# A change to a kernel

A Trainium2 kernel in raw Bass. Each change is traced through the code before it is run; then its result is given, and at the end why.

## The inputs

From the reference program:

~~~python
kernel_name = 'mk_adj_ffn_d2_adj_r2_7f5fae'
~~~

The reference program's inputs, by name, type and shape:

~~~text
x: float32 [4096, 128]
adj: float32 [4096, 4096]
L0_gnn_W: float32 [128, 128]
L0_gnn_B: float32 [128]
L0_ffn_W_ih: float32 [512, 128]
L0_ffn_W_hh: float32 [512, 128]
L0_ffn_b_ih: float32 [512]
L0_ffn_b_hh: float32 [512]
L0_ffn_W_lin: float32 [2, 128]
L0_ffn_b_lin: float32 [2]
L0_ffn_fw_att: float32 [1, 128]
L0_ffn_bw_att: float32 [1, 128]
L1_gnn_neigh_W: float32 [128, 128]
L1_gnn_lin_W: float32 [128, 256]
L1_ffn_ln1_w: float32 [128]
L1_ffn_ln2_w: float32 [128]
L1_ffn_wq: float32 [128, 128]
L1_ffn_wk: float32 [64, 128]
L1_ffn_wv: float32 [64, 128]
L1_ffn_wo: float32 [128, 128]
L1_ffn_router_w: float32 [8, 128]
L1_ffn_w1: float32 [8, 341, 128]
L1_ffn_w2: float32 [8, 128, 341]
L1_ffn_w3: float32 [8, 341, 128]
~~~

## The kernel

This version passes the check below. Parts that the changes do not touch are left out, as marked.

~~~python
import concourse.bass as bass
from concourse import mybir
from contextlib import ExitStack
import numpy as np
F32 = mybir.dt.float32
BF16 = mybir.dt.bfloat16
F16 = mybir.dt.float16
I32 = mybir.dt.int32
ACT = mybir.ActivationFunctionType
ALU = mybir.AluOpType
AX = mybir.AxisListType
RMAX = bass.bass_isa.ReduceOp.max
P = 128
N = 4096
NT = N // P
G = 512
NG = N // G
TPG = G // P
NHEAD, NKV, HD = 4, 2, 32
# ... lines 20 to 25 left out
    def __init__(self, eng, sem, start=0):
        self.eng, self.sem, self.start, self.n = eng, sem, start, 0
# ... lines 28 to 44 left out
    def sb(self, name, shape, dt=F32):
        return self.stack.enter_context(self.nc.sbuf_tensor(f"{self.name}_{name}", shape, dt))
    def ps(self, name, shape, dt=F32):
        return self.stack.enter_context(self.nc.psum_tensor(f"{self.name}_{name}", shape, dt))
    def sem(self, name):
        s = self.nc.alloc_semaphore(f"{self.name}_{name}")
        Phase.used.append(s)
        return s
# ... lines 53 to 86 left out
def normalise(nc, name, T, src, dst, dst_t, rms_weight=None, eps=1e-5, tiles=NT):
    with Phase(nc, name) as ph:
# ... lines 89 to 99 left out
        def _(dve):
# ... lines 101 to 107 left out
            if rms_weight is None:
                nc.vector.tensor_scalar(var[:, :], mv[:, :, 1], eps, None, ALU.add).then_inc(var_ready, 1)
            else:
                s.done(nc.vector.tensor_tensor(tmp[:, :], mv[:, :, 0], mv[:, :, 0], ALU.mult))
                nc.vector.scalar_tensor_tensor(out=var[:, :], in0=mv[:, :, 1], scalar=eps, in1=tmp[:, :],
                                               op0=ALU.add, op1=ALU.add).then_inc(var_ready, 1)
# ... lines 114 to 120 left out
            for t in range(tiles):
                if rms_weight is None:
                    nc.vector.tensor_scalar(dst[:, t, :], src[:, t, :], mv[:, t, 0:1], inv[:, t:t + 1],
                                            ALU.subtract, ALU.mult).then_inc(rows_ready, 1)
# ... lines 125 to 138 left out
        def _(act):
            act.wait_ge(var_ready, 1)
            nc.scalar.activation(root[:, :], var[:, :], ACT.Sqrt).then_inc(root_ready, 1)
            for g in range(tiles // TPG if dst_t is not None else 0):
                act.wait_ge(transposed, g + 1)
                nc.scalar.copy(dst_t[:, g * G:(g + 1) * G], tp[g % 2][:, :]).then_inc(copied, 1)
def load(nc, name, *pairs):
    with Phase(nc, f"load_{name}") as ph:
# ... lines 147 to 149 left out
        def _(sp):
            for dst, src in pairs:
                sp.dma_start(dst, src).then_inc(loaded, 16)
            sp.wait_ge(loaded, 16 * len(pairs))
# ... lines 154 to 183 left out
def neighbour_product(nc, T):
    SB = 4
    NP = NT // SB
    NR = 4
    with Phase(nc, "gnn") as ph:
# ... lines 189 to 198 left out
        units = [(g, p) for g in range(NG) for p in range(NP)]
# ... lines 200 to 230 left out
        def _(act):
            for g in range(NG):
                act.wait_ge(multiplied, (g + 1) * NP)
                nc.scalar.copy(T.agg_t[:, g * G:(g + 1) * G], acc[g % 2][:, :]).then_inc(copied, 1)
        @block.vector
        def _(dve):
            for u, (g, p) in enumerate(units):
                dve.wait_ge(loaded[u % NR], 16 * (u // NR + 1))
                if p == 0:
                    if g >= 2:
                        dve.wait_ge(counted, g - 1)
                    nc.vector.tensor_tensor(dsum[g % 2][:, :, :, :], ring[:, u % NR, :, 0:2, :],
                                            ring[:, u % NR, :, 2:4, :], ALU.add).then_inc(ring_added, 1)
                else:
# ... lines 245 to 248 left out
                    nc.vector.tensor_tensor(pair[:, :, :, :], ring[:, u % NR, :, 0:2, :],
                                            ring[:, u % NR, :, 2:4, :], ALU.add).then_inc(ring_added, 1)
                    dve.wait_ge(ring_added, u + 1)
                    nc.vector.tensor_tensor(dsum[g % 2][:, :, :, :], dsum[g % 2][:, :, :, :], pair[:, :, :, :],
                                            ALU.add).then_inc(summed, 1)
# ... lines 254 to 264 left out
def lstm(nc, T):
# ... lines 266 to 270 left out
    with Phase(nc, "lstm") as ph:
# ... lines 272 to 285 left out
        scale = ph.sb("scale", [P, 2])
# ... lines 287 to 297 left out
        row = ph.sb("row", [P, P])
# ... lines 299 to 328 left out
        def _(pe):
# ... lines 330 to 335 left out
            def step(n):
                t, i = divmod(n, P)
                def part(w, g, k):
# ... lines 339 to 350 left out
                part(0, 2, 1).then_inc(gates_ready, 1)
                part(0, 3, 1).then_inc(gate_o_ready, 1)
# ... lines 353 to 381 left out
        def _(act):
# ... lines 383 to 386 left out
            def step(n):
                t, i = divmod(n, P)
                act.wait_ge(gates_ready, n + 1)
                nc.scalar.activation(tanhs[:, 0:3], gates[t % 2][:, i, :], ACT.Tanh,
                                     scale=unscale).then_inc(tanhs_ready, 1)
                act.wait_ge(gate_o_ready, n + 1)
                nc.scalar.activation(tanh_o[:, :], gate_o[t % 2][:, i:i + 1], ACT.Tanh,
                                     scale=unscale).then_inc(tanh_o_ready, 1)
                act.wait_ge(c_ready, n + 1)
                nc.scalar.activation(tanh_c, c_twice, ACT.Tanh, scale=0.5).then_inc(tanh_c_ready, 1)
# ... lines 397 to 404 left out
            def beside(v):
# ... lines 406 to 418 left out
                if q is not None and r in (7, 12):
# ... lines 420 to 422 left out
                    nc.scalar.activation(sens[:, q % 2, c], sens[:, q % 2, c], ACT.Exp, scale=-2.0).then_inc(sens_ready, 1)
                t = tile_at(v, 12, 0)
                if t is not None:
                    act.wait_ge(transposed, t + 1)
                    nc.scalar.copy(T.xn_t[:, t * P:(t + 1) * P], tp[:, :]).then_inc(xt_ready, 1)
# ... lines 428 to 434 left out
        def _(dve):
            s = Steps(dve, chain)
            s.mark(nc.vector.tensor_tensor(T.bias_rows[:, 0, :], T.bias_rows[:, 0, :], T.bias_rows[:, 1, :], ALU.add))
            s.sync()
            for g, src in enumerate(GATES):
                cols = slice(src * P, (src + 1) * P)
# ... lines 441 to 445 left out
            nc.vector.tensor_reduce(largest[:, 0:1], wtmp[:, :, :], AX.XY, ALU.max,
                                    apply_absolute_value=True).then_inc(largest_ready, 1)
            dve.wait_ge(largest_of_all, 1)
            s.done(nc.vector.tensor_scalar(scale[:, 0:1].bitcast(I32), largest[:, 1:2].bitcast(I32), 0x7F800000, None,
                                           ALU.bitwise_and))
            s.done(nc.vector.tensor_scalar(scale[:, 0:1], scale[:, 0:1], 2.0 ** -20, None, ALU.max))
            nc.vector.tensor_scalar(scale[:, 1:2], scale[:, 0:1], 2.0 ** -13, None, ALU.mult).then_inc(scale_ready, 1)
            dve.wait_ge(scale_ready, 1)
            s.done(nc.vector.reciprocal(scale[:, 0:1], scale[:, 1:2]))
            for w in (win, bias, wtmp):
                s.mark(nc.vector.tensor_scalar(w[:, :, :], w[:, :, :], scale[:, 0:1], None, ALU.mult))
            s.sync()
            s.done(nc.vector.tensor_copy(wrec[:, 0, :, :], wtmp[:, :, :]))
            s.done(nc.vector.tensor_tensor(wrec[:, 1, :, :], wtmp[:, :, :], wrec[:, 0, :, :], ALU.subtract))
# ... lines 460 to 463 left out
            def step(n):
                dve.wait_ge(tanhs_ready, n + 1)
                dve.wait_ge(c_kept, n + 1)
                nc.vector.scalar_tensor_tensor(out=terms[:, :], in0=tanhs[:, 0:2], scalar=1.0, in1=tanhs[:, 2:4],
                                               op0=ALU.add, op1=ALU.mult, accum_out=c_twice).then_inc(c_ready, 1)
                dve.wait_ge(tanh_c_ready, n + 1)
                dve.wait_ge(tanh_o_ready, n + 1)
                nc.vector.scalar_tensor_tensor(out=h_parts[:, n % NH, 0:1], in0=tanh_o[:, :], scalar=1.0,
                                               in1=tanh_c, op0=ALU.add, op1=ALU.mult).then_inc(high_ready, 1)
                nc.vector.scalar_tensor_tensor(out=T.hid_t[:, n:n + 1], in0=tanh_o[:, :], scalar=1.0,
                                               in1=tanh_c, op0=ALU.add, op1=ALU.mult).then_inc(full_ready, 1)
                dve.wait_ge(full_ready, n + 1)
                dve.wait_ge(high_ready, n + 2)
                nc.vector.tensor_tensor(h_parts[:, n % NH, 1:2], T.hid_t[:, n:n + 1], h_parts[:, n % NH, 0:1],
                                        ALU.subtract).then_inc(low_ready, 1)
                dve.wait_ge(c_ready, n + 1)
                nc.vector.tensor_scalar(tanhs[:, 3:4], c_twice, 0.5, None, ALU.mult).then_inc(c_kept, 1)
            def beside(v):
                r = v % PERIOD
                q = quad_at(v, 0)
                if q is not None and r < NPIECE:
                    c = slice(r * PIECE, min((r + 1) * PIECE, G)) if r != NPIECE - 1 else slice(r * PIECE, G)
# ... lines 486 to 490 left out
                if q is not None and NPIECE <= r < NPIECE + QUAD:
                    j = r - NPIECE
                    c = slice(j * P, (j + 1) * P)
# ... lines 494 to 500 left out
                if t is not None:
                    dve.wait_ge(multiplied, (t + 1) * NT)
                    nc.vector.tensor_tensor(T.x[:, t, :], T.x[:, t, :], acc[t % 2][:, :], ALU.add).then_inc(x_added, 1)
# ... lines 504 to 514 left out
                if t is not None:
# ... lines 516 to 518 left out
                    nc.vector.tensor_scalar(var[:, :], mv[:, 1:2], 1e-5, None, ALU.add).then_inc(var_ready, 1)
# ... lines 520 to 525 left out
                if t is not None:
                    dve.wait_ge(shifted_ready, t + 1)
                    nc.vector.tensor_scalar(inv[0][:, :].bitcast(I32), shifted[:, :], -1.0, FIRST_GUESS, ALU.mult,
                                            ALU.add).then_inc(guess_ready, 1)
                t = tile_at(v, 11, 14)
                if t is not None:
# ... lines 532 to 534 left out
                    nc.vector.tensor_scalar(row[:, :], T.x[:, t, :], mv[:, 0:1], inv[1][:, :], ALU.subtract,
# ... lines 536 to 541 left out
        def _(pool):
# ... lines 543 to 545 left out
            for t in range(NT):
# ... lines 547 to 549 left out
                for k in range(3):
# ... lines 551 to 553 left out
                    s.done(nc.gpsimd.tensor_scalar(left[:, :], left[:, :], -0.5, 1.5, ALU.mult, ALU.add))
# ... lines 555 to 558 left out
def add_sequence_sums(nc, T):
    with Phase(nc, "sums") as ph:
# ... lines 561 to 608 left out
        def _(dve):
# ... lines 610 to 616 left out
            s.mark(nc.vector.tensor_tensor(cols[:, 2:3], cols[:, 0:1], cols[:, 1:2], ALU.subtract))
            nc.vector.tensor_scalar(cols[:, 3:4], cols[:, 0:1], -1.0, None, ALU.mult).then_inc(ready, 1)
            for g in range(NG):
                c = slice(g * G, (g + 1) * G)
                dve.wait_ge(one_ready, g + 1)
                s.done(nc.vector.scalar_tensor_tensor(out=cls[:, :], in0=logit[g % 2][:, 0, :], scalar=blin[:, 0:1],
                                                      in1=one[g % 2][:, :], op0=ALU.add, op1=ALU.is_lt))
# ... lines 624 to 626 left out
                s.done(nc.vector.tensor_tensor_scan(out=inc[:, c], data0=w[:, c], data1=zero[:, :],
                                                    initial=start, op0=ALU.add, op1=ALU.add))
            s.done(nc.vector.tensor_tensor(cols[:, 4:5], inc[:, N - 1:N], cols[:, 1:2], ALU.mult))
            def add_back(g):
                dve.wait_ge(transposed, g + 1)
                o = T.x[:, TPG * g:TPG * (g + 1), :]
                nc.vector.tensor_tensor(o, o, back[g % 2][:, :, :], ALU.add).then_inc(added, 1)
            for g in range(NG):
                c = slice(g * G, (g + 1) * G)
                s.done(nc.vector.scalar_tensor_tensor(out=T.hid_t[:, c], in0=inc[:, c], scalar=cols[:, 2:3],
                                                      in1=T.hid_t[:, c], op0=ALU.mult, op1=ALU.add))
                s.done(nc.vector.scalar_tensor_tensor(out=T.hid_t[:, c], in0=w[:, c], scalar=cols[:, 3:4],
                                                      in1=T.hid_t[:, c], op0=ALU.mult, op1=ALU.add))
                nc.vector.tensor_scalar(T.hid_t[:, c], T.hid_t[:, c], cols[:, 4:5], None,
                                        ALU.add).then_inc(update_ready, 1)
# ... lines 642 to 644 left out
def combine_neighbours(nc, T):
    with Phase(nc, "combine") as ph:
# ... lines 647 to 655 left out
        def _(pe):
            pe.wait_ge(loaded, 16)
            for g in range(NG):
                if g >= 2:
                    pe.wait_ge(added, g - 1)
                for k in range(TPG):
                    c = slice((TPG * g + k) * P, (TPG * g + k + 1) * P)
# ... lines 663 to 666 left out
        def _(dve):
            for g in range(NG):
                dve.wait_ge(multiplied, g + 1)
                for k in range(TPG):
                    t = TPG * g + k
                    last = nc.vector.scalar_tensor_tensor(out=T.x[:, t, :], in0=nb[g % 2][:, k, :],
                                                          scalar=T.deg[:, t:t + 1], in1=T.x[:, t, :],
                                                          op0=ALU.mult, op1=ALU.add)
# ... lines 675 to 677 left out
                nc.vector.tensor_tensor(o, o, own[g % 2][:, :, :], ALU.add).then_inc(added, 1)
def split_heads(nc, T):
    NQ, NK = NHEAD * HD, NKV * HD
    with Phase(nc, "heads") as ph:
# ... lines 682 to 685 left out
        largest = ph.sb("largest", [P, 2])
        largest_of_all = ph.sb("largest_of_all", [P, 2])
        largest_ln = ph.sb("largest_ln", [P, 1])
        unscale = ph.sb("unscale", [P, 2])
        scale = ph.sb("scale", [P, 2])
# ... lines 691 to 697 stand in the diff
        q_turned = [ph.ps(f"q_turned{i}", [P, G]) for i in range(2)]
        k_plain, k_turned = ph.ps("k_plain", [P, G]), ph.ps("k_turned", [P, G])
        vp = [ph.ps(f"vp{i}", [P, TPG, NK]) for i in range(2)]
        w_loaded, ln_loaded, wv_loaded = ph.sem("w_loaded"), ph.sem("ln_loaded"), ph.sem("wv_loaded")
        chain, largest_ready, all_ready, weights_ready = (ph.sem(n) for n in ("chain", "largest_ready", "all_ready", "weights_ready"))
# ... lines 703 to 705 left out
        q_ready, k_ready, ones_ready = ph.sem("q_ready"), ph.sem("k_ready"), ph.sem("ones_ready")
        q_high_ready, q_low_ready = ph.sem("q_high_ready"), ph.sem("q_low_ready")
        k_high_ready, k_low_ready = ph.sem("k_high_ready"), ph.sem("k_low_ready")
        q_high_placed, q_low_placed, k_high_placed, k_low_placed = (
            [ph.sem(f"{n}_placed{i}") for i in range(2)] for n in ("q_high", "q_low", "k_high", "k_low"))
        ks_ready = ph.sem("ks_ready")
        block = ph.block()
        def rows(i):
            return slice(i * HD, (i + 1) * HD)
        @block.sync
        def _(sp):
# ... lines 717 to 719 left out
            def load_tables(g):
# ... lines 721 to 723 left out
                sp.dma_start(cos[g % 2][:, :], T.D["cos"][:, g * G:(g + 1) * G]).then_inc(tables[g % 2], 16)
                sp.dma_start(sin[g % 2][:, :], T.D["sin"][:, g * G:(g + 1) * G]).then_inc(tables[g % 2], 16)
            def place(g):
                c = slice(g * G, (g + 1) * G)
                sp.wait_ge(q_high_ready, g + 1)
# ... lines 729 to 740 stand in the diff
                sp.wait_ge(k_high_placed[i], 16 * NKV * (NG // 2))
                sp.wait_ge(k_low_placed[i], 16 * NKV * (NG // 2))
        @block.tensor
        def _(pe):
            pe.wait_ge(wv_loaded, 16)
            pe.wait_ge(weights_ready, 2)
            for g in range(NG):
# ... lines 748 to 760 left out
                nc.tensor.matmul(k_plain[:, :], wqk[:, 2 * NQ:2 * NQ + 2 * NK], x, start=True, stop=True)
                nc.tensor.matmul(k_turned[:, :], wqk[:, 2 * NQ + 2 * NK:], x, start=True, stop=True).then_inc(k_projected, 1)
        @block.vector
        def _(dve):
            s = Steps(dve, chain)
            dve.wait_ge(w_loaded, 16)
            nc.vector.tensor_reduce(largest[:, 0:1], raw[:, 0:NQ], AX.X, ALU.max, apply_absolute_value=True)
            nc.vector.tensor_reduce(largest[:, 1:2], raw[:, 2 * NQ:2 * NQ + 2 * NK], AX.X, ALU.max,
                                    apply_absolute_value=True).then_inc(largest_ready, 1)
            dve.wait_ge(ln_loaded, 16)
            s.mark(nc.vector.tensor_reduce(largest_ln[:, :], ln[:, :], AX.X, ALU.max, apply_absolute_value=True))
# ... lines 772 to 780 left out
            s.mark(nc.vector.reciprocal(scale[:, :], unscale[:, :]))
            s.mark(nc.vector.scalar_tensor_tensor(out=T.score_unit[:, :], in0=unscale[:, 0:1],
                                                  scalar=float(1.0 / np.sqrt(np.float32(HD))), in1=unscale[:, 1:2],
                                                  op0=ALU.mult, op1=ALU.mult))
            s.sync()
            nc.vector.tensor_scalar(wqk[:, 0:2 * NQ], raw[:, 0:2 * NQ], scale[:, 0:1], None,
                                    ALU.mult).then_inc(weights_ready, 1)
            nc.vector.tensor_scalar(wqk[:, 2 * NQ:], raw[:, 2 * NQ:], scale[:, 1:2], None,
                                    ALU.mult).then_inc(weights_ready, 1)
            def turn(g):
# ... lines 791 to 793 left out
                if g >= 2:
                    dve.wait_ge(q_low_ready, g - 1)
                    dve.wait_ge(q_high_ready, g - 1)
                    dve.wait_ge(q_ready, g - 1)
                nc.vector.tensor_tensor(q[b][:, :], q_plain[b][:, :], cos[b][:, :], ALU.mult)
# ... lines 799 to 808 stand in the diff
                dve.wait_ge(v_ready, g + 1)
                nc.vector.tensor_copy(T.v[:, TPG * g:TPG * (g + 1), :, :],
                                      vp[b][:, :, :].rearrange("p t (k d) -> p t k d", k=NKV)).then_inc(v_stored, 1)
                if g >= 2:
                    dve.wait_ge(q_low_placed[b], 16 * NHEAD * (g // 2))
                    dve.wait_ge(k_low_placed[b], 16 * NKV * (g // 2))
# ... lines 815 to 821 stand in the diff
                    lows(g - 1)
            lows(NG - 1)
        @block.gpsimd
        def _(pool):
            for h in range(NKV):
                nc.gpsimd.memset(T.ks[h][3 * HD:3 * HD + 2, :], MAX_UNIT).then_inc(ks_ready, 1)
            pool.wait_ge(ks_ready, NKV)
# ... lines 829 to 831 left out
            def place_low(g):
                c = slice(g * G, (g + 1) * G)
                pool.wait_ge(k_low_ready, g + 1)
                for h in range(NKV):
                    pool.dma_start(T.ks[h][rows(2), c], k_low[g % 2][rows(2 * h), :]).then_inc(k_low_placed[g % 2], 16)
            for g in range(NG):
                b = g % 2
# ... lines 839 to 845 stand in the diff
        @block.scalar
        def _(act):
            def place_low(g):
                c = slice(g * G, (g + 1) * G)
                act.wait_ge(q_low_ready, g + 1)
                for h in range(NHEAD):
                    act.dma_start(T.qs[h][rows(1), c], q_low[g % 2][rows(h), :]).then_inc(q_low_placed[g % 2], 16)
            for g in range(NG):
                b = g % 2
                c = slice(g * G, (g + 1) * G)
                if g >= 2:
                    act.wait_ge(q_high_placed[b], 16 * 2 * NHEAD * (g // 2))
                    act.wait_ge(k_high_placed[b], 16 * NKV * (g // 2))
# ... lines 859 to 865 stand in the diff
                if g >= 1:
# ... lines 867 to 877 stand in the diff
        scored, reduced, neg_ready = ph.sem("scored"), ph.sem("reduced"), ph.sem("neg_ready")
        high_ready, halves_ready = ph.sem("high_ready"), ph.sem("halves_ready")
# ... lines 880 to 885 stand in the diff
        def _(pe):
            def flatten(g):
                pe.wait_ge(halves_ready, TPG * (g + 1))
                if g >= 1:
                    pe.wait_ge(placed, g)
# ... lines 891 to 893 left out
                                                   T.ident16[:, :])
                last.then_inc(flat_ready, 1)
            for u, (g, k, h, c) in enumerate(units):
                if (k, h, c) == (1, 0, 0) and g >= 1:
                    flatten(g - 1)
# ... lines 899 to 904 stand in the diff
                    last = nc.tensor.matmul(o, T.qs[h][0:K, t * P:(t + 1) * P], T.ks[h // 2][0:K, s * G:(s + 1) * G],
                                            start=True, stop=(s != g))
                    if s == g:
                        last = nc.tensor.matmul(o, T.ident16[:, :], T.future_keys[:, k, :], start=False, stop=True)
                last.then_inc(scored, 1)
            flatten(NG - 1)
        @block.vector
        def _(dve):
            for u, (g, k, h, c) in enumerate(units):
                w = min(2, g + 1 - 2 * c)
                t = g * TPG + k
# ... lines 916 to 923 stand in the diff
                        dve.wait_ge(halves_ready, t - 1)
                    nc.vector.tensor_reduce(neg[:, k % 2, :], part[:, k % 2, :, 0:g // 2 + 1], AX.X, ALU.max,
                                            negate=True).then_inc(neg_ready, 1)
                    dve.wait_ge(neg_ready, t + 1)
                    if g >= 2:
# ... lines 929 to 932 left out
                    nc.vector.scalar_tensor_tensor(out=halves[g % 2][:, k, :, 1], in0=neg[:, k % 2, :],
                                                   scalar=1 / MAX_UNIT, in1=halves[g % 2][:, k, :, 0],
                                                   op0=ALU.mult, op1=ALU.subtract).then_inc(halves_ready, 1)
        @block.gpsimd
        def _(pool):
            def part(i):
                return T.v_parts[:, :, :, i * HD:(i + 1) * HD]
            s = Steps(pool, split)
            s.done(nc.gpsimd.tensor_copy(part(0), T.v[:, :, :, :]))
            s.done(nc.gpsimd.tensor_tensor(T.v[:, :, :, :], T.v[:, :, :, :], part(0), ALU.subtract))
            s.done(nc.gpsimd.tensor_copy(part(1), T.v[:, :, :, :]))
# ... lines 944 to 954 stand in the diff
    NB = 4
    BEHIND = 4
    with Phase(nc, "attend") as ph:
        sc = [ph.ps(f"sc{i}", [P, 2, G]) for i in range(2)]
        heads = [ph.ps(f"heads{h}", [VW, G]) for h in range(NHEAD)]
        exp32 = [T.xn_t[:, i * 2 * G:(i + 1) * 2 * G].rearrange("p (k q) -> p k q", k=2) for i in range(NB)]
        high = [ph.sb(f"high{i}", [P, 2, G], F16) for i in range(NB)]
        low = [ph.sb(f"low{i}", [P, 2, G], F16) for i in range(NB)]
# ... lines 963 to 966 left out
        scored, exps_ready, multiplied = ph.sem("scored"), ph.sem("exps_ready"), ph.sem("multiplied")
# ... lines 968 to 971 left out
        units = [(g, 2 * pair, h) for g in range(NG) for pair in range(2 * (g + 1)) for h in range(NHEAD)]
        first_of = [units.index((g, 0, 0)) for g in range(NG)] + [len(units)]
        def queries(u):
            g, tile, h = units[u]
            return slice(2 * P if tile == TPG * g + 2 else 0, G)
# ... lines 977 to 982 left out
        def _(sp):
            sp.wait_ge(wo_zeroed, 1)
            for part in range(3):
                sp.dma_start(wo[part * HD:(part + 1) * HD, :, 0:P],
                             T.D["wo"].rearrange("(h d) o -> d h o", d=HD)).then_inc(loaded, 16)
        @block.tensor
        def _(pe):
            def score(u):
                g, tile, h = units[u]
# ... lines 992 to 994 left out
                for k in range(2):
                    o = sc[u % 2][:, k, c]
                    last = nc.tensor.matmul(o, T.ks[h // 2][0:K, (tile + k) * P:(tile + k + 1) * P],
                                            T.qs[h][0:K, g * G + c.start:(g + 1) * G],
# ... lines 999 to 1002 left out
                last.then_inc(scored, 1)
            def multiply(u):
                g, tile, h = units[u]
# ... lines 1006 to 1009 left out
                for k in range(2):
                    values = T.v_parts[:, tile + k, h // 2, :]
                    for part in (high, low):
                        last = nc.tensor.matmul(heads[h][:, c], values, part[u % NB][:, k, c],
                                                start=(tile == 0 and k == 0 and part is high),
                                                stop=True, skip_group_check=True)
                last.then_inc(multiplied, 1)
            def project(g, k):
                if g * TPG + k >= 2:
                    pe.wait_ge(added, g * TPG + k - 1)
                for h in range(NHEAD):
                    o = sc[k % 2][:, h // 2, (h % 2) * (P + 1):(h % 2 + 1) * (P + 1)]
# ... lines 1022 to 1025 left out
            for u in range(len(units)):
# ... lines 1027 to 1040 left out
            for u in range(len(units) - BEHIND, len(units)):
# ... lines 1042 to 1046 left out
        def _(act):
            unit = act.alloc_register("score_unit")
            act.reg_load(unit, T.score_unit[0:1, 0:1].bitcast(I32))
            def heads_away(g):
# ... lines 1051 to 1053 left out
                for h in range(NHEAD):
                    nc.scalar.copy(ot[:, h, :], heads[h][:, :]).then_inc(heads_out, 1)
            for u in range(len(units)):
                c = queries(u)
                act.wait_ge(scored, u + 1)
                if u >= NB:
                    act.wait_ge(low_ready, u - NB + 1)
                exp = nc.scalar.activation(exp32[u % NB][:, :, c], sc[u % 2][:, :, c], ACT.Exp, bias=PROB_SHIFT,
                                           scale=unit)
                if u % 2:
                    if u >= NB:
                        act.wait_ge(multiplied, u - NB + 1)
                    exp = nc.scalar.activation(high[u % NB][:, :, c], sc[u % 2][:, :, c], ACT.Exp, bias=PROB_SHIFT,
                                               scale=unit)
# ... lines 1068 to 1078 left out
        def _(dve):
            def add_tile(g, k):
                t = TPG * g + k
                dve.wait_ge(projected, t + 1)
                s2 = sc[k % 2][:, :, 0:2 * (P + 1)].rearrange("p a (b c) -> p a b c", b=2)
# ... lines 1084 to 1088 left out
                for h in range(NHEAD):
                    ins = nc.vector.scalar_tensor_tensor(out=T.xn[:, t, :], in0=s2[:, h // 2, h % 2, 0:P],
                                                         scalar=inv[:, k % 2, h:h + 1], in1=T.xn[:, t, :],
                                                         op0=ALU.mult, op1=ALU.add)
# ... lines 1093 to 1096 left out
            for u in range(len(units)):
# ... lines 1098 to 1104 left out
                nc.vector.tensor_tensor(low[u % NB][:, :, c], exp32[u % NB][:, :, c], high[u % NB][:, :, c],
                                        ALU.subtract).then_inc(low_ready, 1)
# ... lines 1107 to 1113 left out
def route(nc, T):
    with Phase(nc, "route") as ph:
# ... lines 1116 to 1125 left out
        high16 = ph.sb("high16", [P, NT, NE], F16)
# ... lines 1127 to 1134 left out
        def _(sp):
# ... lines 1136 to 1138 left out
            for c, (h0, hn) in enumerate(HCH):
# ... lines 1140 to 1158 left out
        def _(act):
            act.wait_ge(less_max_ready, 1)
            nc.scalar.activation(e[:, :, :], logits[:, :, :], ACT.Exp).then_inc(exps_ready, 1)
            for g in range(NG):
                act.wait_ge(transposed, g + 1)
                act.wait_ge(route_zeroed, 1)
                nc.scalar.copy(T.route_t[0:2 * NE, g * G:(g + 1) * G], back[g % 2][:, :]).then_inc(copied, 1)
        @block.vector
        def _(dve):
# ... lines 1168 to 1172 left out
            s.mark(nc.vector.tensor_reduce(T.largest[:, 0:1], T.xn_t[:, 0:N], AX.X, ALU.max,
                                           apply_absolute_value=True))
            for j, (w, w_loaded) in enumerate(((T.w1, w1_loaded), (T.w3, w3_loaded))):
                dve.wait_ge(w_loaded, 16)
                s.mark(nc.vector.tensor_reduce(T.largest[:, 1 + j:2 + j], w[:, :, :], AX.XY, ALU.max,
# ... lines 1178 to 1180 left out
            s.done(nc.vector.tensor_reduce(neg[:, :], logits[:, :, :], AX.X, ALU.max, negate=True))
            nc.vector.tensor_tensor(logits[:, :, :], logits[:, :, :], wide(neg[:, :]), ALU.add).then_inc(less_max_ready, 1)
            dve.wait_ge(exps_ready, 1)
            s.done(nc.vector.tensor_reduce(s1[:, :], e[:, :, :], AX.X, ALU.add))
# ... lines 1185 to 1191 left out
            s.mark(nc.vector.tensor_tensor(s1[:, :], top[:, :, 0], top[:, :, 1], ALU.add))
            s.sync()
            s.done(nc.vector.tensor_scalar(s1[:, :], s1[:, :], 1e-9, None, ALU.add))
# ... lines 1195 to 1210 left out
            nc.vector.scalar_tensor_tensor(out=parts[:, :, 1, :], in0=hot[:, 0, :, :], scalar=ROUTE_SCALE,
                                           in1=high16[:, :, :], op0=ALU.mult, op1=ALU.subtract).then_inc(weights_ready, 1)
def experts(nc, T, out):
    NC = len(HCH)
    FIRST_AND_OTHERS = (slice(0, 1), slice(1, NE))
    with Phase(nc, "experts") as ph:
        w13 = ph.sb("w13", [P, 2, 2, NE, HID], F16)
        f = [ph.sb(f"f{i}", [P, 2, G], F16) for i in range(2)]
        sel = ph.sb("sel", [P, NE, P], F16)
        top = ph.sb("top", [P, 3])
        scale = ph.sb("scale", [P, 2])
# ... lines 1222 to 1247 left out
        def _(pe):
# ... lines 1249 to 1251 left out
            def ups(g, b, e):
# ... lines 1253 to 1259 left out
                for c, (h0, hn) in enumerate(HCH):
                    u = NC * e + c
                    pe.wait_ge(hidden_ready, LEAD + g * (NE * NC) + u - 1)
                    for j in range(2):
                        for n, (wp, fp) in enumerate(((0, 0), (0, 1), (1, 0))):
# ... lines 1265 to 1267 left out
            def downs(g, e):
                pe.wait_ge(scaled_ready, LEAD + g * NE + e - 1)
                for c, (h0, hn) in enumerate(HCH):
# ... lines 1271 to 1293 left out
        def _(act):
            lead(act, weight_ready, silu_ready, f_high)
            def high_of_f(g, b):
                nc.scalar.activation(f[b][:, 0, :], T.xn_t[:, bass.ds(g * G, G)], ACT.Copy,
                                     scale=scale[:, 0:1]).then_inc(f_high, 1)
            act.wait_ge(scale_ready, 1)
            high_of_f(0, 0)
            for which in FIRST_AND_OTHERS:
                for j, w in enumerate((T.w1, T.w3)):
                    nc.scalar.activation(w13[:, j, 0, which, :], w[:, which, :], ACT.Copy,
                                         scale=scale[:, 1:2]).then_inc(w_high, 1)
            with act.Fori(0, NG // 2) as gg:
                for b in range(2):
                    g = gg * 2 + b
                    for e in range(NE):
# ... lines 1309 to 1313 left out
                        nc.scalar.copy(weight[e % 2][:, :], spread[:, :]).then_inc(weight_ready, 1)
                        for c, (h0, hn) in enumerate(HCH):
# ... lines 1316 to 1318 left out
                            nc.scalar.activation(act_out[u % 2][0:hn, :], up[u % 2][0][0:hn, :],
                                                 ACT.Silu, scale=unscale[0:hn, 2:3]).then_inc(silu_ready, 1)
        @block.vector
        def _(dve):
# ... lines 1323 to 1332 left out
            s.mark(nc.vector.reciprocal(scale[:, :], unscale[:, 0:2]))
            s.sync()
            nc.vector.tensor_scalar(top[:, 0:1], top[:, 0:1], 1.0, None, ALU.mult).then_inc(scale_ready, 1)
            def low_of_f(g, b):
                dve.wait_ge(f_high, LEAD + g + 1)
                nc.vector.scalar_tensor_tensor(out=f[b][:, 1, :], in0=T.xn_t[:, bass.ds(g * G, G)], scalar=scale[:, 0:1],
                                               in1=f[b][:, 0, :], op0=ALU.mult, op1=ALU.subtract).then_inc(f_low, 1)
            def add_group(g):
                o = T.x[:, bass.ds(g * TPG, TPG), :].rearrange("p t c -> p (t c)")
                n = T.xn[:, bass.ds(g * TPG, TPG), :].rearrange("p t c -> p (t c)")
                nc.vector.tensor_tensor(o, o, n, ALU.add).then_inc(summed, 1)
                dve.wait_ge(summed, g + 1)
                dve.wait_ge(back_ready, LEAD + g + 1)
                nc.vector.tensor_tensor(o, o, back[:, :, :].rearrange("p t c -> p (t c)"), ALU.add).then_inc(added, 1)
            low_of_f(0, 0)
            for n, which in enumerate(FIRST_AND_OTHERS):
                for j, w in enumerate((T.w1, T.w3)):
                    dve.wait_ge(w_high, 2 * n + j + 1)
                    nc.vector.scalar_tensor_tensor(out=w13[:, j, 1, which, :], in0=w[:, which, :], scalar=scale[:, 1:2],
                                                   in1=w13[:, j, 0, which, :], op0=ALU.mult,
                                                   op1=ALU.subtract).then_inc(w_low, 1)
            with dve.Fori(0, NG // 2) as gg:
                for b in range(2):
# ... lines 1356 to 1362 left out
                    for e in range(NE):
                        if e == 3:
                            low_of_f(g + 1, 1 - b)
                        for c, (h0, hn) in enumerate(HCH):
# ... lines 1367 to 1380 left out
        def _(pool):
# ... lines 1382 to 1385 left out
            for part in range(2):
                pool.wait_ge(sel_ready, part + 1)
                nc.gpsimd.affine_select(out=sel[:, :, :], in_=sel[:, :, :], compare_op=ALU.not_equal,
                                        fill=1 / ROUTE_SCALE, base=-part * NE, pattern=[[-1, NE], [0, P]],
                                        channel_multiplier=1).then_inc(sel_ready, 1)
            pool.wait_ge(zeroed, 1)
            with pool.Fori(0, NG) as g:
                for e in range(NE):
# ... lines 1394 to 1396 left out
                    if e == 0:
                        nc.gpsimd.tensor_tensor(total[0][:, :], zero[:, :], scaled[0][:, :],
                                                ALU.add).then_inc(total_ready, 1)
                    else:
                        pool.wait_ge(total_ready, LEAD + g * NE + e)
                        nc.gpsimd.tensor_tensor(total[e % 2][:, :], total[(e - 1) % 2][:, :], scaled[e % 2][:, :],
                                                ALU.add).then_inc(total_ready, 1)
# ... lines 1404 to 1423 left out
def program(nc, D, out):
    T = Tensors()
    Phase.used.clear()
    with ExitStack() as ctx:
        def sb(name, shape, dt=F32):
            return ctx.enter_context(nc.sbuf_tensor(name, shape, dt))
        T.x = sb("x", [P, NT, P])
        T.xn = sb("xn", [P, NT, P])
        T.xn_t = sb("xn_t", [P, N + G])
        T.ident = sb("ident", [P, P])
        T.ones = sb("ones", [P, P])
        T.tiny = sb("tiny", [P, 1])
        T.D = D
# ... lines 1437 to 1464 left out
        with ExitStack() as third:
            def sb3(name, shape, dt=F32):
                return third.enter_context(nc.sbuf_tensor(name, shape, dt))
            with ExitStack() as fourth:
                T.h1 = fourth.enter_context(nc.sbuf_tensor("h1", [P, NT, P], F32))
                T.ln_w = fourth.enter_context(nc.sbuf_tensor("ln_w", [P, P], F32))
                load(nc, "ln1", (T.ln_w[:, :], D["ln1"].broadcast_to([P, P])))
# ... lines 1472 to 1477 stand in the diff
            T.past_queries = sb3("past_queries", [P, TPG, G], BF16)
            with ExitStack() as till_attend:
                T.v = till_attend.enter_context(nc.sbuf_tensor("v", [P, NT, NKV, HD], F32))
                split_heads(nc, T)
                T.future_keys = till_attend.enter_context(nc.sbuf_tensor("future_keys", [P, TPG, G], BF16))
# ... lines 1483 to 1485 left out
        with ExitStack() as fifth:
            T.route_t = fifth.enter_context(nc.sbuf_tensor("route_t", [P, N], F16))
# ... lines 1488 to 1497 left out
def rope_tables():
    inv = 1.0 / 10000.0 ** (np.arange(0, HD, 2, dtype=np.float32) / HD)
    freqs = np.outer(np.arange(N, dtype=np.float32), inv)
    emb = np.concatenate([freqs, freqs], axis=-1)
    cos, sin = np.cos(emb).T, np.sin(emb).T
    sign = np.where(np.arange(HD) < HD // 2, -1.0, 1.0).astype(np.float32)[:, None]
    return np.tile(cos, (P // HD, 1)), np.tile(sin * sign, (P // HD, 1))
def adjacency_blocks(adj):
    return np.ascontiguousarray(adj.reshape(NT, P, NT, P).transpose(0, 3, 2, 1)).reshape(NT, P, NT * P)
def layouts(inputs):
    a = {k: np.asarray(v) for k, v in inputs.items()}
    t = lambda w: np.ascontiguousarray(np.swapaxes(w, -1, -2))
    row = lambda w: np.ascontiguousarray(w.reshape(1, -1))
    cos, sin = rope_tables()
    heads = np.concatenate([a["L1_ffn_wq"], a["L1_ffn_wk"]]).reshape(NHEAD + NKV, HD, P)
    swapped = np.concatenate([heads[:, HD // 2:], heads[:, :HD // 2]], axis=1)
    twice = lambda w: np.repeat(w, 2, axis=0)
    wqk = np.concatenate([heads[:NHEAD], swapped[:NHEAD], twice(heads[NHEAD:]), twice(swapped[NHEAD:])])
    return {
# ... lines 1517 to 1524 left out
        "cos": cos, "sin": sin, "router_w": t(a["L1_ffn_router_w"]),
# ... lines 1526 to 1538 left out
~~~

## The check

Each version is built for the chip and then run in the instruction-level simulator with its race detector on. The run must end, and the outputs must be finite and agree with the reference within bounds. A version can fail by a data race, a semaphore race, a deadlock, NaN or inf, wrong values, a read of memory that it has not written, or a refusal by the build. The simulator fills memory that was never written with NaN and refuses most reads of bytes that still belong to an earlier tile. The race detector takes semaphore waits and drains, with what follows from them, as order. Queue order serves between TensorE's matmuls and transposes, except in the row-tile case below; on another engine it does not order a compute instruction's write after an earlier compute instruction's read, whatever the distance. It also counts as data races, when nothing orders them, two engines on one PSUM bank and 32-partition quadrant, reads included; two matmuls from different row tiles of one tiling mode into one bank and quadrant; and two Pool instructions in which different Q7 cores both read or both write the same 16 partitions, the cores being counted from each operand's start partition. A wait on an engine's compute instruction covers its earlier compute instructions. Most reads of SBUF or PSUM bytes last written under another tensor's name are refused, padding included.

## Change 1, to the kernel above

~~~diff
--- before.py
+++ after.py
@@ -691,7 +691,10 @@
         cos = [ph.sb(f"cos{i}", [P, G]) for i in range(2)]
         sin = [ph.sb(f"sin{i}", [P, G]) for i in range(2)]
         q, qs = ([ph.sb(f"{n}{i}", [P, G]) for i in range(2)] for n in ("q", "qs"))
-        k, ks = ([ph.sb(f"{n}{i}", [P, G]) for i in range(2)] for n in ("k", "ks"))
+        k, ks = ([ph.sb(f"{n}{i}", [P, G]) for i in range(m)] for n, m in (("k", 3), ("ks", 2)))
+        d = ph.sb("d", [P, G])
+        d_high, d_low = ph.sb("d_high", [P, G], F16), ph.sb("d_low", [P, G], F16)
+        d_ready, d_high_ready, d_low_ready, d_placed = (ph.sem(n) for n in ("d_ready", "d_high_ready", "d_low_ready", "d_placed"))
         q_high, q_low = ([ph.sb(f"{n}{i}", [P, G], F16) for i in range(2)] for n in ("q_high", "q_low"))
         k_high, k_low = ([ph.sb(f"{n}{i}", [P, G], F16) for i in range(2)] for n in ("k_high", "k_low"))
         q_plain = [ph.ps(f"q_plain{i}", [P, G]) for i in range(2)]
@@ -729,12 +732,21 @@
                 for h in range(NHEAD):
                     for i in (0, 2):
                         sp.dma_start(T.qs[h][rows(i), c], q_high[g % 2][rows(h), :]).then_inc(q_high_placed[g % 2], 16)
+            def place_difference(p):
+                c = slice(p * G, (p + 1) * G)
+                sp.wait_ge(d_low_ready, p + 1)
+                for h in range(NKV):
+                    sp.dma_start(T.kd[h][0:2 * HD, c], d_high[2 * h * HD:2 * (h + 1) * HD, :]).then_inc(d_placed, 16)
+                    sp.dma_start(T.kd[h][rows(2), c], d_low[rows(2 * h), :]).then_inc(d_placed, 16)
             load_tables(0)
             load_tables(1)
             for g in range(NG):
                 if g + 2 < NG:
                     load_tables(g + 2)
                 place(g)
+                if g % 2 == 0 and 1 <= g // 2 <= NPAIR:
+                    place_difference(g // 2 - 1)
+            sp.wait_ge(d_placed, 16 * 2 * NKV * NPAIR)
             for i in range(2):
                 sp.wait_ge(q_high_placed[i], 16 * 2 * NHEAD * (NG // 2))
                 sp.wait_ge(q_low_placed[i], 16 * NHEAD * (NG // 2))
@@ -799,10 +811,12 @@
                 nc.vector.tensor_tensor(qs[b][:, :], q_turned[b][:, :], sin[b][:, :], ALU.mult).then_inc(q_turned_by, 1)
                 dve.wait_ge(k_projected, g + 1)
                 if g >= 2:
-                    dve.wait_ge(k_low_ready, g - 1)
-                    dve.wait_ge(k_high_ready, g - 1)
                     dve.wait_ge(k_ready, g - 1)
-                nc.vector.tensor_tensor(k[b][:, :], k_plain[:, :], cos[b][:, :], ALU.mult)
+                if g >= 3:
+                    dve.wait_ge(k_low_ready, g - 2)
+                    dve.wait_ge(k_high_ready, g - 2)
+                    dve.wait_ge(d_ready, min((g - 1) // 2, NPAIR))
+                nc.vector.tensor_tensor(k[g % 3][:, :], k_plain[:, :], cos[b][:, :], ALU.mult)
                 nc.vector.tensor_tensor(ks[b][:, :], k_turned[:, :], sin[b][:, :], ALU.mult).then_inc(k_turned_by, 1)
             def lows(g):
                 b = g % 2
@@ -815,7 +829,16 @@
                 dve.wait_ge(q_high_ready, g + 1)
                 nc.vector.tensor_tensor(q_low[b][:, :], q[b][:, :], q_high[b][:, :], ALU.subtract).then_inc(q_low_ready, 1)
                 dve.wait_ge(k_high_ready, g + 1)
-                nc.vector.tensor_tensor(k_low[b][:, :], k[b][:, :], k_high[b][:, :], ALU.subtract).then_inc(k_low_ready, 1)
+                nc.vector.tensor_tensor(k_low[b][:, :], k[g % 3][:, :], k_high[b][:, :], ALU.subtract).then_inc(k_low_ready, 1)
+                p = g // 2
+                if b and p < NPAIR:
+                    if p >= 1:
+                        dve.wait_ge(d_placed, 16 * 2 * NKV * p)
+                    nc.vector.tensor_tensor(d[:, :], k[(g - 1) % 3][:, :], k[g % 3][:, :], ALU.subtract).then_inc(d_ready, 1)
+                    dve.wait_ge(d_ready, p + 1)
+                    nc.vector.tensor_copy(d_high[:, :], d[:, :]).then_inc(d_high_ready, 1)
+                    dve.wait_ge(d_high_ready, p + 1)
+                    nc.vector.tensor_tensor(d_low[:, :], d[:, :], d_high[:, :], ALU.subtract).then_inc(d_low_ready, 1)
             for g in range(NG):
                 turn(g)
                 if g >= 1:
@@ -839,7 +862,7 @@
                 pool.wait_ge(q_turned_by, g + 1)
                 nc.gpsimd.tensor_tensor(q[b][:, :], q[b][:, :], qs[b][:, :], ALU.add).then_inc(q_ready, 1)
                 pool.wait_ge(k_turned_by, g + 1)
-                nc.gpsimd.tensor_tensor(k[b][:, :], k[b][:, :], ks[b][:, :], ALU.add).then_inc(k_ready, 1)
+                nc.gpsimd.tensor_tensor(k[g % 3][:, :], k[g % 3][:, :], ks[b][:, :], ALU.add).then_inc(k_ready, 1)
                 if g >= 1:
                     place_low(g - 1)
             place_low(NG - 1)
@@ -859,7 +882,7 @@
                 act.wait_ge(q_ready, g + 1)
                 nc.scalar.copy(q_high[b][:, :], q[b][:, :]).then_inc(q_high_ready, 1)
                 act.wait_ge(k_ready, g + 1)
-                nc.scalar.copy(k_high[b][:, :], k[b][:, :]).then_inc(k_high_ready, 1)
+                nc.scalar.copy(k_high[b][:, :], k[g % 3][:, :]).then_inc(k_high_ready, 1)
                 act.wait_ge(k_high_ready, g + 1)
                 for h in range(NKV):
                     act.dma_start(T.ks[h][0:2 * HD, c], k_high[b][2 * h * HD:2 * (h + 1) * HD, :]).then_inc(k_high_placed[b], 16)
@@ -867,11 +890,15 @@
                     place_low(g - 1)
             place_low(NG - 1)
 MAX_UNIT = 2.0 ** 15
+NPAIR = (NG - 1) // 2
+LOWEST = -3e38
 def row_maxima(nc, T):
     K = 3 * HD
     with Phase(nc, "maxima") as ph:
         sc = [ph.ps(f"sc{i}", [P, 2, G]) for i in range(3)]
         flat = ph.ps("flat", [2, NHEAD, G], F16)
+        more = [ph.sb(f"more{i}", [P, G]) for i in range(3)]
+        more_ready = ph.sem("more_ready")
         part = ph.sb("part", [P, 2, NHEAD, NG // 2])
         neg = ph.sb("neg", [P, 2, NHEAD])
         halves = [ph.sb(f"halves{i}", [P, TPG, NHEAD, 2], F16) for i in range(2)]
@@ -880,6 +907,7 @@
         flat_ready, placed, split = ph.sem("flat_ready"), ph.sem("placed"), ph.sem("split")
         block = ph.block()
         units = [(g, k, h, c) for g in range(NG) for k in range(TPG) for h in range(NHEAD) for c in range(g // 2 + 1)]
+        doubled = [2 * c + 1 < g for g, k, h, c in units]
         tiles_done = [sum(NHEAD * (g // 2 + 1) * TPG for g in range(t // TPG)) + NHEAD * (t // TPG // 2 + 1) * (t % TPG + 1)
                       for t in range(NT)]
         @block.tensor
@@ -899,6 +927,13 @@
                 if u >= 3:
                     pe.wait_ge(reduced, u - 2)
                 t = g * TPG + k
+                if doubled[u]:
+                    nc.tensor.matmul(sc[u % 3][:, 0, :], T.qs[h][0:K, t * P:(t + 1) * P], T.kd[h // 2][0:K, c * G:(c + 1) * G],
+                                     start=True, stop=True)
+                    nc.tensor.matmul(sc[u % 3][:, 1, :], T.qs[h][0:K, t * P:(t + 1) * P],
+                                     T.ks[h // 2][0:K, (2 * c + 1) * G:(2 * c + 2) * G],
+                                     start=True, stop=True).then_inc(scored, 1)
+                    continue
                 for j in range(min(2, g + 1 - 2 * c)):
                     s = 2 * c + j
                     o = sc[u % 3][:, j, :]
@@ -916,8 +951,14 @@
                 if h == 0 and c == 0 and t >= 2:
                     dve.wait_ge(neg_ready, t - 1)
                 dve.wait_ge(scored, u + 1)
-                nc.vector.reduce_max(part[:, k % 2, h, c:c + 1], sc[u % 3][:, 0:w, :].rearrange("p a s -> p (a s)"),
-                                     AX.X).then_inc(reduced, 1)
+                if doubled[u]:
+                    dve.wait_ge(more_ready, sum(doubled[:u + 1]))
+                    m = more[(sum(doubled[:u + 1]) - 1) % 3][:, :]
+                    nc.vector.tensor_tensor_reduce(out=m, in0=m, in1=sc[u % 3][:, 1, :], scale=1.0, scalar=LOWEST, op0=ALU.add, op1=ALU.max,
+                                                   accum_out=part[:, k % 2, h, c:c + 1]).then_inc(reduced, 1)
+                else:
+                    nc.vector.reduce_max(part[:, k % 2, h, c:c + 1], sc[u % 3][:, 0:w, :].rearrange("p a s -> p (a s)"),
+                                         AX.X).then_inc(reduced, 1)
                 if h == NHEAD - 1 and c == g // 2:
                     dve.wait_ge(reduced, tiles_done[t])
                     if t >= 2:
@@ -944,11 +985,22 @@
             s.done(nc.gpsimd.tensor_tensor(part(2), T.v[:, :, :, :], part(1), ALU.subtract))
         @block.scalar
         def _(act):
-            for g in range(NG):
+            def place(g):
                 act.wait_ge(flat_ready, g + 1)
                 for h in range(NHEAD):
                     last = nc.scalar.copy(T.qs[h][3 * HD:3 * HD + 2, g * G:(g + 1) * G], flat[:, h, :])
                 last.then_inc(placed, 1)
+            pairs = [u for u in range(len(units)) if doubled[u]]
+            place(0)
+            for n, u in enumerate(pairs):
+                g, k, h, c = units[u]
+                if (k, h, c) == (2, 0, 0):
+                    place(g - 1)
+                act.wait_ge(scored, u + 1)
+                if n >= 3:
+                    act.wait_ge(reduced, pairs[n - 3] + 1)
+                nc.scalar.activation(more[n % 3][:, :], sc[u % 3][:, 0, :], ACT.Relu).then_inc(more_ready, 1)
+            place(NG - 1)
 def attend(nc, T):
     PROB_SHIFT = 8.0
     K = 3 * HD + 2
@@ -1472,6 +1524,7 @@
                 normalise(nc, "rms1", T, T.xn, T.h1, T.xn_t, rms_weight=T.ln_w, eps=1e-6)
             T.qs = [sb3(f"qs{h}", [P, N], F16) for h in range(NHEAD)]
             T.ks = [sb3(f"ks{h}", [P, N], F16) for h in range(NKV)]
+            T.kd = [sb3(f"kd{h}", [P, NPAIR * G], F16) for h in range(NKV)]
             T.score_unit = sb3("score_unit", [P, 1])
             T.v_parts = sb3("v_parts", [P, NT, NKV, VW], BF16)
             T.ident16 = sb3("ident16", [P, P], F16)
~~~

### Trace

1. Hunks in order.
 - `heads` buffers: `k` grows from 2 to 3 slots. `d` is [128,512] fp32; `d_high` and `d_low` are F16. There are four new semaphores.
 - SP: `place_difference(p)` copies into `T.kd`, with a final wait on `d_placed`.
 - DVE `turn`: the `k` waits shift and the slot becomes `g % 3`.
 - DVE `lows`: `k_low` uses `g % 3`, and odd groups build `d`, `d_high`, `d_low`.
 - Pool and ACT: `k[g % 3]`.
 - `maxima`: `more` (3 × [128,512] fp32), `more_ready`, `doubled`. PE, DVE and ACT each get a pair path.
 - `program`: `T.kd`, two F16 tensors of 1536 columns.

2. Arithmetic. max(a, b) = b + relu(a − b). `d` is `k[(g - 1) % 3]` minus `k[g % 3]`, the even tile minus the odd one. PE multiplies queries by `T.kd[...]` columns `c*G` into half 0 and by odd tile `2c+1` into half 1; ACT takes Relu of half 0; DVE adds half 1 and takes the maximum. `doubled` means `2c+1 < g`, so both tiles lie strictly before the diagonal tile and neither needs the mask. At g=7, c runs 0..3 and c=0,1,2 are doubled; NPAIR = 7//2 = 3 covers them.

3. Contents of `T.kd`. Rows 0:64 come from `d_high[64h:64h+64]`; rows 64:96 come from `d_low[64h:64h+32]`. The key projection has each KV head twice, so these are the right heads. PE reads `0:K` with K=96, so every row read is written. Columns 0..1535 are written for p=0,1,2. The query rows carry high, low, high: high·high, low·high and high·low all appear.

4. Could slot `k[g % 3]` be overwritten too early? DVE order is turn(0), turn(1), lows(0), turn(2), lows(1), turn(3), lows(2), and so on.
 - turn(3) writes slot 0, last used by g=0. It waits `k_low_ready` 1, `k_high_ready` 1, `k_ready` 2, `d_ready` min(1,3)=1. The difference of pair 0 is in lows(1), already issued, so this neither hangs nor misses a reader.
 - turn(5) writes slot 2, used by g=2, a member of pair 1; it waits `d_ready` 2, from lows(3), already issued.
 - turn(7) waits 3, from lows(5), which reads k of groups 4 and 5.
 - lows(g) runs after turn(g+1), which wrote slot (g+1)%3, distinct from the slots of g and g−1.

5. The removed waits at g ≥ 2 were `k_low_ready` g−1 and `k_high_ready` g−1. Did they also protect `k_high[b]`? ACT rewrites `k_high[b]` at group g while lows(g−2) read that buffer. ACT first waits `k_ready` g+1; Pool gives it after `k_turned_by` g+1, which DVE raises in turn(g), after lows(g−2) on its queue. A wait on a DVE instruction covers earlier ones, so the read is ordered. `ks[b]` keeps `dve.wait_ge(k_ready, g - 1)`, covering Pool's read. `k_low[b]` keeps its `k_low_placed` wait. Nothing else visible leaned on the removed lines.

6. The `d` chain. `d_high` waits `d_ready` p+1, and `d_low` waits `d_high_ready` p+1; these close the same-engine read-after-write, which the Trainium skill's Vector page says the automatic `DRAIN` after each op does not make safe. At p=1 DVE waits `d_placed` 64. Each `place_difference` makes 2 × NKV = 4 copies of 16, so 64 is the whole batch 0. Batch 1 is not issued until `d_low_ready` 2, so its increments cannot fill the count. Batch 0 followed `d_low_ready` 1, so DVE's old reads of `d` and `d_high` are ordered too. SP's final wait is 16·2·2·3 = 192.

7. Can SP block the phase? `place_difference` runs at g=2,4,6, after `place(g)` and, at g=2 and 4, `load_tables(g + 2)`. At g=2 it needs lows(1), behind turn(2), whose tables were requested at SP's g=0. At g=6 it needs lows(5), behind turn(6), whose tables were requested at g=4. ACT's group 5 needs place(3), which follows the g=2 difference, and lows(1) does not need group 5. The waits inside `load_tables` are left out, but the tables always lead by two groups. No cycle appears.

8. Is the pair path free of PSUM collisions? `sc[i]` is two 2 KiB banks. Both matmuls finish before `scored` on the second counts, since matmuls complete in order. ACT reads only half 0 and DVE only half 1: separate banks. PE reuses the slot after `reduced` u−2, i.e. after unit u−3; that DVE instruction waited on its own Relu through `more_ready`, so ACT's read is covered transitively. The plain branch reads one or both halves, but ACT does not visit those units.

9. `more` slots. The n-th pair writes slot n%3 after `reduced >= pairs[n - 3] + 1`. DVE waits the count of doubled units through u, and its slot is that count minus one, matching ACT's n. At u of the first pair, (2,0,0,0), count 1 gives slot 0. Of 320 units 192 are doubled, and the last has slot 191%3 = 2 on both sides. DVE's in-place output touches equal addresses in fp32; one operand is in PSUM and one in SBUF, so the limit of one PSUM tensor input is kept. `accum_out` goes to fp32 SBUF. LOWEST = −3e38 is a finite fp32. `part` keeps its `neg_ready` wait, and the later reduction waits `reduced` for the tile.

10. Does ACT, now interleaving `place`, deadlock? place(0) waits `flat_ready` 1, made by PE at (1,1,0,0). Groups 0 and 1 have no doubled units, so DVE proceeds without ACT. In g=2 ACT serves the units of k=0 and 1, then at (2,2,0,0) calls place(1), needing flatten(1). PE issues that at (2,1,0,0), earlier; it needs `halves_ready` 8 and `placed` 1, both already attainable. The same holds through g=7: place(6) at (7,2,0,0) after flatten(6) at (7,1,0,0). flatten(7) needs `placed` 7, and place(0)..place(6) are seven. place(7) is the tail. Each g ≥ 2 has (2,0,0) doubled, so no call is skipped. The hidden wait before `halves` cannot be read in full.

11. PE's `continue` skips the ordinary `last.then_inc(scored, 1)`, but the second pair matmul carries its own increment, so each unit adds exactly one.

12. Could F16 overflow in `d_high`? The difference is at most twice the key magnitude. The exact scale is in left-out lines; it comes from maxima of weights and layer norm, which suggests a bound real rows rarely approach. Any small rounding shifts only a softmax offset, which cancels.

13. Space. `T.kd` adds 6144 bytes, `heads` 6144 temporary, `more` 6144 temporary. The total cannot be formed because many allocations are left out. Visible long-lived tensors and temporaries come to roughly 180 KiB in `heads`, below about 208 KiB. PSUM in `maxima` stays at 6 + 2 banks.

14. The forecast is a pass. The riskiest access is the third `k` slot being reused while the difference still reads it; `dve.wait_ge(d_ready, min((g - 1) // 2, NPAIR))` closes it. The `k_high[b]` rewrite is closed by `k_turned_by` covering earlier DVE reads. What remains open is the unseen space total, the F16 headroom and the builder's form of `tensor_tensor_reduce`.

Verdict before the run: it passes the check (chance of passing: 82 in 100).

### Result

The version passed the check. It also gave the right result on a Trainium2 chip.

## Why change 1 passed

A near version failed with a data race:

~~~text
RaceCondition: Single-core race (core 0)
WRITE(maxima_larger) without proper synchronization with prior op WRITE(maxima_larger) which is DVE instruction #25128, but this WRITE is only synchronized with DVE instructions through #25126.
[cut]
~~~

From that version to this one:

~~~diff
--- before.py
+++ after.py
@@ -899,5 +899,4 @@
         flat = ph.ps("flat", [2, NHEAD, G], F16)
         more = [ph.sb(f"more{i}", [P, G]) for i in range(3)]
-        larger = ph.sb("larger", [P, G])
         more_ready = ph.sem("more_ready")
         part = ph.sb("part", [P, 2, NHEAD, NG // 2])
@@ -955,6 +954,6 @@
                 if doubled[u]:
                     dve.wait_ge(more_ready, sum(doubled[:u + 1]))
-                    nc.vector.tensor_tensor_reduce(out=larger[:, :], in0=more[(sum(doubled[:u + 1]) - 1) % 3][:, :],
-                                                   in1=sc[u % 3][:, 1, :], scale=1.0, scalar=LOWEST, op0=ALU.add, op1=ALU.max,
+                    m = more[(sum(doubled[:u + 1]) - 1) % 3][:, :]
+                    nc.vector.tensor_tensor_reduce(out=m, in0=m, in1=sc[u % 3][:, 1, :], scale=1.0, scalar=LOWEST, op0=ALU.add, op1=ALU.max,
                                                    accum_out=part[:, k % 2, h, c:c + 1]).then_inc(reduced, 1)
                 else:
@@ -993,9 +992,9 @@
                 last.then_inc(placed, 1)
             pairs = [u for u in range(len(units)) if doubled[u]]
+            place(0)
             for n, u in enumerate(pairs):
                 g, k, h, c = units[u]
                 if (k, h, c) == (2, 0, 0):
-                    for before in (range(g) if g == 2 else (g - 1,)):
-                        place(before)
+                    place(g - 1)
                 act.wait_ge(scored, u + 1)
                 if n >= 3:
~~~

The scratch result of `tensor_tensor_reduce` is where it could most easily break. With `out=m`, slot n%3 passes from ACT to DVE and back. ACT refills it only after `act.wait_ge(reduced, pairs[n - 3] + 1)`, which covers DVE's last read and write there. DVE then waits for `more_ready` at n+1 before writing. Successive writes to one slot are therefore ordered.

The near version wrote one `larger` buffer for every pair. Inside a tile, DVE at unit u is ordered, through `scored` and PE's `reduced` wait, only after unit u−3; the `more_ready` route reaches back three pairs. There nothing waited for the preceding pair's write. The message fits: a prior write by #25128, synchronisation through #25126. The later write is likely the next pair's reduction, two units on: by its code the near version cannot get past g = 2, where only every second unit is doubled. That DVE queue order does not order these two writes comes from the message; the Vector page measures only read-after-write.

Moving `place(0)` ahead of the loop also matters, by the code. With both early places at (2,2,0,0), PE's `flatten(1)` at (2,1,0,0) would wait for `placed` 1 while ACT waited for that unit's `scored`. The near run reported the race, so that deadlock is not run.

The trace in hindsight. The forecast was right. Steps 9 and 10 decided it: step 9 quotes the `reduced` wait and the matching slot index, and step 10 runs `place(0)` before `flatten(1)`. Step 9 never asks about two DVE writes in succession, though its lines close that. Step 14 named a different access as riskiest; the near run points to the scratch write.

The recount gives 320 units, 192 doubled, last slot 2, and 8 for `halves_ready` at `flatten(1)`.

Steps 7, 10, 12 and 13 leaned on left-out lines, and "roughly 180 KiB" was an estimate. The result settles space, the legality of `tensor_tensor_reduce`, and F16 headroom for the inputs checked.

To carry over. When an instruction gains a scratch output that is written on every trip of an unrolled loop, check that a wait orders each write after the previous write to the same buffer. Reusing an input slot that another engine refills under a wait supplies that order.
